# A change to a kernel

A Trainium2 kernel in raw Bass. Each change is traced through the code before it is run; then its result is given, and at the end why.

## The inputs

From the reference program:

~~~python
kernel_name = 'mk_prb_d2_jaxref_r8_3534d8'
~~~

The reference program's inputs, by name, type and shape:

~~~text
L0_attn_inputs: float32 [8, 1024, 128]
L0_attn_key_param_tokens: float32 [512, 128]
L0_attn_value_param_tokens: float32 [512, 128]
L0_ffn_norm_scale: float32 [128]
L0_ffn_wg: float32 [128, 16]
L0_ffn_bg: float32 [16]
L0_ffn_w1: float32 [16, 128, 256]
L0_ffn_b1: float32 [16, 256]
L0_ffn_w2: float32 [16, 128, 128]
L0_ffn_b2: float32 [16, 128]
L1_attn_Wq: float32 [128, 128]
L1_attn_Wk: float32 [128, 128]
L1_attn_Wv: float32 [128, 128]
L1_attn_Wb: float32 [128, 4]
L1_attn_conv_q_w: float32 [128, 1, 4]
L1_attn_conv_k_w: float32 [128, 1, 4]
L1_attn_conv_v_w: float32 [128, 1, 4]
L1_attn_rms_w: float32 [32]
L1_attn_Wo: float32 [128, 128]
L1_ffn_w_gate: float32 [352, 128]
L1_ffn_w_up: float32 [352, 128]
L1_ffn_w_down: float32 [128, 352]
~~~

## The kernel

This version passes the check below. Parts that the changes do not touch are left out, as marked.

~~~python
import math
from contextlib import ExitStack
import numpy as np
import concourse.bass as bass
from concourse import mybir
F32 = mybir.dt.float32
F32R = mybir.dt.float32r
BF16 = mybir.dt.bfloat16
I32 = mybir.dt.int32
ALU = mybir.AluOpType
ACT = mybir.ActivationFunctionType
AX = mybir.AxisListType.X
P = 128
BATCH, SEQ, DIM = 8, 1024, 128
TOKENS = BATCH * SEQ
TILE = 512
SUBS = TILE // P
TILES = TOKENS // TILE
# ... lines 19 to 25 left out
HEADS, HD = 4, 32
TAPS = 4
CH = 32
# ... lines 29 to 32 left out
GROUPS = SEQ // GROUP
# ... lines 34 to 40 left out
        self.eng, self.sem, self.base, self.n = eng, sem, base, 0
# ... lines 42 to 45 left out
def wait_free(eng, sem, t, per_tile, depth=2):
    if isinstance(t, int) and t < depth:
        return
    eng.wait_ge(sem, (t - (depth - 1)) * per_tile)
def wait_landed(eng, sems, t, u, per_tile):
    eng.wait_ge(sems[u], (t // 2 + 1) * per_tile)
# ... lines 52 to 58 left out
def sweep(eng, tiles, stages, straight_steps=0):
    most = max(lag for lag, _ in stages)
    first = max(most + 2 + (most % 2), straight_steps)
    def straight(s):
        for lag, stage in stages:
            if 0 <= s - lag < tiles:
                stage(s - lag, (s - lag) % 2)
    for s in range(first):
        straight(s)
    with eng.Fori(first // 2, tiles // 2) as i:
        for u in range(2):
            for lag, stage in stages:
                stage(2 * i + (u - lag), (u - lag) % 2)
    for s in range(tiles, tiles + most):
        straight(s)
# ... lines 74 to 106 left out
def tile_of(ap, t, u):
    half = slice(GROUPS // 2 * u, GROUPS // 2 * u + GROUPS // 2)
    return ap[half, :, bass.ds(t // 2 * GROUP, GROUP)].rearrange("g p t -> p g t")
def by_group(ap):
    return ap.rearrange("p (g t) -> p g t", t=GROUP)
def broadcast_rows(ap, rows):
    return ap.rearrange("(a n) -> a n", a=1).to_broadcast([rows, ap.shape[0]])
def two_blocks_kernel(nc, x, key, value, norm_scale, wg, bg, w1, b1, w2, b2,
                      Wq, Wk, Wv, Wb, conv_q, conv_k, conv_v, rms_w, Wo, w_gate, w_up, w_down, out):
    with ExitStack() as ctx:
# ... lines 117 to 120 left out
        w = dict(
            setup_sems=[],
            late=ctx.enter_context(nc.semaphore("late_loads")),
# ... lines 124 to 147 left out
        kept = dict(
            kq=scratch("kq_scratch", [GROUPS, P, 2, BATCH * GROUP]),
# ... lines 150 to 157 left out
        def first(name, shape, dt=F32):
# ... lines 159 to 170 left out
        with ExitStack() as front:
# ... lines 172 to 175 left out
            with ExitStack() as raw:
                def until_experts(name, shape, dt=F32):
                    return raw.enter_context(nc.sbuf_tensor(name, shape, dt))
# ... lines 179 to 197 left out
def setup_pass(nc, w, x, key, norm_scale, wg, bg, b1, rms_w, Wo, w_gate, w_up, w_down):
    with ExitStack() as ctx:
        def sb(name, shape, dt=F32):
            return ctx.enter_context(nc.sbuf_tensor(name, shape, dt))
        def sem(name):
            w["setup_sems"].append(ctx.enter_context(nc.semaphore(name)))
            return w["setup_sems"][-1]
# ... lines 205 to 209 left out
        ps = [ctx.enter_context(nc.psum_tensor(f"setup_ps{i}", [P, 512], F32)) for i in range(3)]
        loaded = sem("setup_loaded")
        gpsimd_done, filled = sem("setup_gpsimd"), sem("setup_filled")
        chain_sem, turned, taken = sem("setup_chain"), sem("setup_turned"), sem("setup_taken")
# ... lines 214 to 222 left out
        def _(block):
# ... lines 224 to 248 left out
            def _(pool):
# ... lines 250 to 256 left out
                for h in range(HEADS):
                    rows = slice(HD * h, HD * h + HD)
# ... lines 259 to 351 left out
def turn_pass(nc, w, f, x, value, w1, w2, b2, Wq, Wk, Wv, Wb, conv_q, conv_k, conv_v):
    with ExitStack() as ctx:
        def sb(name, shape, dt=F32):
            return ctx.enter_context(nc.sbuf_tensor(name, shape, dt))
        def sem(name):
            w["setup_sems"].append(ctx.enter_context(nc.semaphore(name)))
            return w["setup_sems"][-1]
# ... lines 359 to 363 left out
        inv = [sb(f"inv{i}", [P, SUBS]) for i in range(2)]
# ... lines 365 to 378 left out
        ps_o = ctx.enter_context(nc.psum_tensor("first_o", [P, SUBS, DIM], F32))
# ... lines 380 to 389 left out
        def _(block):
# ... lines 391 to 406 left out
            def _(dve):
# ... lines 408 to 470 left out
                def add(t, u):
# ... lines 472 to 593 left out
def tokens_pass(nc, w, f):
    with ExitStack() as ctx:
        def sb(name, shape, dt=F32):
            return ctx.enter_context(nc.sbuf_tensor(name, shape, dt))
        def sem(name):
            return ctx.enter_context(nc.semaphore(name))
# ... lines 600 to 605 left out
        ps_o = [ctx.enter_context(nc.psum_tensor(f"tok_o{i}", [P, SUBS, DIM], F32)) for i in range(2)]
# ... lines 607 to 611 left out
        at = 2 * FFN
# ... lines 613 to 623 left out
        GATES_FROM = 4
        ROUNDS = max(MIXED_HERE + 2, GATES_FROM + TILES // 2)
        def gate_tiles(s):
            first = 2 * (s - GATES_FROM)
            return (first, first + 1) if 0 <= first < TILES else ()
        @nc_block(nc)
        def _(block):
            @block.vector
            def _(dve):
# ... lines 633 to 672 left out
                def add(n):
# ... lines 674 to 783 left out
def experts_pass(nc, w, f):
    with ExitStack() as ctx:
        def sb(name, shape, dt=F32):
            return ctx.enter_context(nc.sbuf_tensor(name, shape, dt))
        def sem(name):
            return ctx.enter_context(nc.semaphore(name))
# ... lines 790 to 850 left out
        def _(block):
# ... lines 852 to 879 left out
            def _(pe):
# ... lines 881 to 897 left out
                def down_proj(t, parity, e):
                    bank = ps_y[parity].rearrange("p j d -> p (j d)")
                    if single(e):
# ... lines 901 to 903 left out
                        pe.matmul(bank, w["w2"][:, e, :], glu_a[e % 4][:, :], start=(e == 0), stop=False,
                                  skip_group_check=True).then_inc(down, 1)
# ... lines 906 to 913 left out
                    pe.matmul(bank, w2_lo[:, i, :], hi, start=False, stop=(e == E - 1),
                              skip_group_check=True).then_inc(down_split, 1)
# ... lines 916 to 1001 left out
            def _(dve):
# ... lines 1003 to 1020 left out
                def add(t, parity):
# ... lines 1022 to 1041 left out
                def count(t):
                    dve.wait_ge(added, t + 1)
                    for j in range(SUBS):
                        at = bass.ds(SUBS * t + j, 1)
# ... lines 1046 to 1083 left out
def project_pass(nc, w, kept):
    with ExitStack() as ctx:
        def sb(name, shape, dt=F32):
            return ctx.enter_context(nc.sbuf_tensor(name, shape, dt))
        def sem(name):
            return ctx.enter_context(nc.semaphore(name))
        HIST = TAPS - 1
        NT = TILE // CH
# ... lines 1092 to 1101 left out
        silu_k, silu_v = [sb(f"silu_k{i}", [P, TILE]) for i in range(2)], [sb(f"silu_v{i}", [P, TILE]) for i in range(2)]
        tanh_b, beta = [sb(f"tanh_b{i}", [P, TILE]) for i in range(2)], [sb(f"beta{i}", [P, TILE]) for i in range(2)]
        q_rows = sb("q_rows", [P, TILE])
        k_rows = [sb(f"k_rows{i}", [P, TILE]) for i in range(2)]
        sq = [sb(f"sq{k}", [P, TILE]) for k in range(2)]
# ... lines 1107 to 1113 stand in the diff
        stats_chain, stats_ready = sem("stats3_chain"), sem("stats3_ready")
        stats_rooted, stats_shifted = sem("stats3_rooted"), sem("stats3_shifted")
# ... lines 1116 to 1120 left out
        squared, to_square, inverted = sem("squared"), sem("to_square"), sem("n_inverted")
        out_ready, stored = sem("prj_out_ready"), [sem(f"prj_stored{i}") for i in range(2)]
# ... lines 1123 to 1128 left out
        def _(block):
            @block.gpsimd
            def _(pool):
# ... lines 1132 to 1135 left out
                def heads_invert(t, u):
                    pool.wait_ge(head_chain, 4 * t + 1)
                    pool.tensor_tensor(inv[:, :], n2[:, :], w["minus_half"][:, 0:1].to_broadcast([P, NT]), ALU.pow)\
                        .then_inc(inverted, 1)
# ... lines 1140 to 1142 left out
            def _(dve):
# ... lines 1144 to 1146 left out
                def quant_max(t, u):
# ... lines 1148 to 1152 left out
                def quant_scale(t, u):
# ... lines 1154 to 1172 left out
                def quant_subtract(t, u):
                    dve.wait_ge(round_chain, 2 * t + 1)
                    x = xq[u][:, :, :].rearrange(flat)
                    dve.scalar_tensor_tensor(x, q_over[:, :], FP4_SHIFT * FP4_ONE, x, ALU.add, ALU.subtract)\
# ... lines 1177 to 1182 left out
                def heads_turn(t, u):
                    wait_sent(dve, stored, t, u, 64)
                    dve.wait_ge(squashed, 4 * t + 4)
                    if not (isinstance(t, int) and t == 0):
                        dve.wait_ge(out_ready, 2 * t)
# ... lines 1188 to 1195 stand in the diff
                    dve.wait_ge(squared, 2 * t + 1)
                    wait_free(dve, inverted, t, 1, depth=1)
                    dve.tensor_reduce(n2[:, :], sums(0), AX, ALU.add).then_inc(head_chain, 1)
                def sum_q(t, u):
                    dve.wait_ge(squared, 2 * t + 2)
                    dve.tensor_reduce(w["q_norm2"][:, bass.ds(t, 1), :].rearrange("p a n -> p (a n)"), sums(1),
                                      AX, ALU.add).then_inc(head_chain, 1)
                def divide_k(t, u):
                    dve.wait_ge(inverted, t + 1)
                    r = k_rows[u][:, :].rearrange("p (n d) -> p n d", d=HD)
                    dve.tensor_tensor(r, r, inv[:, :].unsqueeze(2).to_broadcast([P, NT, HD]), ALU.mult)\
                       .then_inc(head_chain, 1)
                def back_k(t, u):
# ... lines 1209 to 1211 left out
                    dve.tensor_tensor(kb_out[u][:, :], k_out[u][:, :], beta[u][:, :], ALU.mult)\
                       .then_inc(out_ready, 1)
                def lower_n(t, u):
                    dve.wait_ge(nT_ready, t + 1)
# ... lines 1216 to 1222 stand in the diff
            def _(act):
                for part in (nT_hi[0], nT_lo[0]):
                    act.activation(part[:, 0:HIST], w["ident"][:, 0:HIST], ACT.Copy, scale=0.0).then_inc(no_past, 1)
                def normalise(t, u):
                    if isinstance(t, int) and t == 2:
# ... lines 1228 to 1230 left out
                    for j in range(SUBS):
                        at = bass.ds(SUBS * t + j, 1)
                        act.activation(xn[u][:, j, :], acc[:, at, :].rearrange("p a d -> p (a d)"), ACT.Identity,
                                       scale=w["rs2"][:, at], bias=w["shift"][:, at]).then_inc(xn_ready, 1)
                def square(t, u):
                    for k, rows in enumerate((k_rows[u], q_rows)):
                        act.wait_ge(to_square, 2 * t + k + 1)
                        act.activation(sq[k][:, :], rows[:, :], ACT.Square).then_inc(squared, 1)
# ... lines 1239 to 1247 left out
                def keep_n(t, u):
                    act.wait_ge(n_turned, t + 1)
                    wait_free(act, convolved, t, 4)
                    act.activation(nT_hi[u][:, HIST:], ps_n[:, :], ACT.Copy).then_inc(nT_ready, 1)
# ... lines 1252 to 1282 left out
            def _(pe):
# ... lines 1284 to 1314 left out
                def betas(t, u):
                    if not (isinstance(t, int) and t == 0):
# ... lines 1317 to 1320 left out
                sweep(pe, TILES, [(1, lambda t, u: convolve(t, u, (0,))), (0, turn), (1, turn_q),
                                  (1, lambda t, u: convolve(t, u, (1, 2))), (1, betas)])
            @block.sync
            def _(sp):
                def store_q(t, u):
                    sp.wait_ge(qT_ready, t + 1)
# ... lines 1327 to 1333 stand in the diff
                      .then_inc(stored[u], 16)
                def store_query(t, u):
                    sp.wait_ge(squashed, 4 * t + 1)
                    sp.dma_start(tile_of(kept["kq"][:, :, 1, :], t, u), by_group(q_out[u][:, :]))\
                      .then_inc(query_stored[u], 16)
                sweep(sp, TILES, [(1, store_query), (1, store_q), (2, store)])
                for u in range(2):
                    sp.wait_ge(q_stored[u], 16 * TILES // 2)
                    sp.wait_ge(stored[u], 64 * TILES // 2)
                    sp.wait_ge(query_stored[u], 16 * TILES // 2)
def delta_pass(nc, w, kept):
    with ExitStack() as ctx:
        def sb(name, shape, dt=F32):
            return ctx.enter_context(nc.sbuf_tensor(name, shape, dt))
        def sem(name):
            return ctx.enter_context(nc.semaphore(name))
        def ps(name, shape):
            return ctx.enter_context(nc.psum_tensor(name, shape, F32))
        CG = GROUP // CH
        HB = BATCH // 2
        k_in = [sb(f"k_in{i}", [P, NCH, CH]) for i in range(2)]
# ... lines 1355 to 1392 stand in the diff
        def _(block):
            @block.sync
            def _(sp):
                whole = "p n t -> p (n t)"
                def load_k(g):
                    if g >= 2:
                        sp.wait_ge(grammed, QUARTERS * (g - 1))
# ... lines 1400 to 1426 stand in the diff
            def _(pool):
                fill = Chain(pool, eye_filled, 0)
# ... lines 1429 to 1443 stand in the diff
                            wait_before_product(pe, passed, gram_taken, n - 1)
                        for i in range(8):
                            for rows in heads():
# ... lines 1447 to 1506 stand in the diff
                    for quarter in quarters:
                        act.wait_ge(grammed, QUARTERS * g + quarter + 1)
                        act.activation(lt[:, :, 8 * quarter:8 * quarter + 8].rearrange("p c n -> p n c"),
                                       ps_g[quarter % 2][:, :, 0, :], ACT.Copy).then_inc(lt_copied, 1)
# ... lines 1511 to 1542 stand in the diff
            def _(dve):
                def take_gram(g, quarter):
                    if quarter == 0 and g >= 4:
                        dve.wait_ge(out_done, STEPS * (g - 3))
                    part = slice(8 * quarter, 8 * quarter + 8)
                    dve.wait_ge(lt_copied, QUARTERS * g + quarter + 1)
                    dve.tensor_tensor(ak[g % 4][:, 0, part, :], ps_g[quarter % 2][:, :, 1, :],
                                      w["upper"][:, 1, :].unsqueeze(1).to_broadcast([P, 8, CH]), ALU.mult)\
# ... lines 1551 to 1557 stand in the diff
                def multiply(g, j):
# ... lines 1559 to 1571 stand in the diff
                        multiply(g, j)
                    for g, j in columns:
                        subtract(g, j)
                def turn_t(g):
# ... lines 1576 to 1629 stand in the diff
                    take_gram(0, quarter)
                turn_gram(0)
# ... lines 1632 to 1642 stand in the diff
def finish_pass(nc, w, kept, out):
    with ExitStack() as ctx:
        def sb(name, shape, dt=F32):
            return ctx.enter_context(nc.sbuf_tensor(name, shape, dt))
        def sem(name):
            return ctx.enter_context(nc.semaphore(name))
        def ps(name, shape):
            return ctx.enter_context(nc.psum_tensor(name, shape, F32))
        NT = TILE // CH
        NB = FFN // FP4
        o_in = [sb(f"o_in{i}", [P, TILE]) for i in range(2)]
        x_in = [sb(f"x_in{i}", [P, TILE]) for i in range(2)]
        rows, sq = sb("o_rows", [P, TILE]), sb("o_sq", [P, TILE])
        m2, inv = sb("o_m2", [P, NT]), sb("o_inv", [P, NT])
# ... lines 1657 to 1665 left out
        ps_u = [[ps(f"fin_{a}{i}", [P, 512]) for i in range(2)] for a in "gu"]
        ps_h = [ps(f"fin_h{c}", [P, TILE]) for c in range(3)]
# ... lines 1668 to 1674 stand in the diff
        h_chain, h_ready, h_turned, h_copied = sem("h_chain"), sem("h_ready"), sem("h_turned"), sem("h_copied")
        down, final, stored = sem("ffn_down"), sem("final"), [sem(f"fin_stored{i}") for i in range(2)]
# ... lines 1677 to 1683 left out
        def _(block):
            @block.gpsimd
# ... lines 1686 to 1699 stand in the diff
                def store(t, u):
                    sp.wait_ge(final, t + 1)
                    sp.dma_start(out.rearrange("b s d -> (b s) d").rearrange("(j p) d -> p j d", p=P)
                                 [:, bass.ds(SUBS * t, SUBS), :], result[u][:, :, :]).then_inc(stored[u], 16)
                sweep(sp, TILES, [(0, load), (2, store)])
                for u in range(2):
                    sp.wait_ge(stored[u], 16 * TILES // 2)
            @block.tensor
            def _(pe):
                def up_proj(t, u, subtiles):
                    wait_landed(pe, x_loaded, t, u, 16)
                    for j in subtiles:
                        for a, read, done in ((0, silued, gate_up), (1, up_copied, up)):
                            if not (isinstance(t, int) and t == 0 and j < 2):
# ... lines 1714 to 1725 left out
                def project(t, u):
                    pe.wait_ge(o_ready, t + 1)
# ... lines 1728 to 1730 left out
                    for j in range(SUBS):
# ... lines 1732 to 1735 left out
                        for c, (at, n) in enumerate(FCH):
# ... lines 1737 to 1739 left out
                sweep(pe, TILES, [(2, turn_h), (0, lambda t, u: up_proj(t, u, (0, 1))), (2, project),
                                  (0, lambda t, u: up_proj(t, u, (2, 3)))])
            @block.scalar
            def _(act):
                def silu(t, u, subtiles):
                    wait_free(act, joined, t, 1)
                    for j in subtiles:
                        act.wait_ge(gate_up, SUBS * t + j + 1)
                        act.activation(gated[u][:, j, :], ps_u[0][j % 2][:, 0:FFN], ACT.Silu).then_inc(silued, 1)
# ... lines 1749 to 1756 stand in the diff
                        if c == 0 and not (isinstance(t, int) and t == 0):
                            act.wait_ge(down, t)
                        act.activation(hT[c][0:n, :], ps_h[c][0:n, :], ACT.Copy).then_inc(h_copied, 1)
                def size_h(t, u):
                    for h in range(2):
                        act.wait_ge(h_scaled, 2 * t + h + 1)
                        if not (isinstance(t, int) and t == 0):
# ... lines 1764 to 1768 left out
                def finish(t, u):
                    act.wait_ge(down, t + 1)
                    wait_sent(act, stored, t, u, 16)
                    act.activation(result[u][:, :, :], ps_f[:, :, :], ACT.Copy).then_inc(final, 1)
                act.wait_ge(c_set, 1)
                sweep(act, TILES, [(1, square_o), (2, copy_h), (0, lambda t, u: silu(t, u, (0, 1))),
# ... lines 1775 to 1801 stand in the diff
                    wait_free(dve, h_turned, t, 3)
                    dve.wait_ge(silued, SUBS * (t + 1))
# ... lines 1804 to 1807 left out
                spread = lambda a, h: a.rearrange("p (j g) -> p j g", j=SUBS)[:, 2 * h:2 * h + 2, :].unsqueeze(3)\
                                       .to_broadcast([P, 2, NB, FP4])
                def max_h(t, u):
                    dve.wait_ge(joined, t + 1)
                    if not (isinstance(t, int) and t == 0):
# ... lines 1813 to 1815 left out
                def scale_h(t, u):
# ... lines 1817 to 1838 left out
                def subtract_h(h):
                    def stage(t, u):
                        dve.wait_ge(round_chain, 4 * t + 1 + h)
                        x = half(hid[u], h)
                        dve.scalar_tensor_tensor(x, half(over, h), FP4_SHIFT * FP4_ONE, x, ALU.add, ALU.subtract)\
                           .then_inc(round_chain, 1)
                    return stage
                def multiply_h(h):
                    def stage(t, u):
                        dve.wait_ge(round_chain, 4 * t + 3 + h)
                        dve.wait_ge(h_chain, 4 * t + 4)
# ... lines 1850 to 1856 stand in the diff
_INS = ["L0_attn_inputs", "L0_attn_key_param_tokens", "L0_attn_value_param_tokens", "L0_ffn_norm_scale", "L0_ffn_wg",
        "L0_ffn_bg", "L0_ffn_w1", "L0_ffn_b1", "L0_ffn_w2", "L0_ffn_b2", "L1_attn_Wq", "L1_attn_Wk", "L1_attn_Wv",
# ... lines 1859 to 1873 left out
~~~

## The check

Each version is built for the chip and then run in the instruction-level simulator with its race detector on. The run must end, and the outputs must be finite and agree with the reference within bounds. A version can fail by a data race, a semaphore race, a deadlock, NaN or inf, wrong values, a read of memory that it has not written, or a refusal by the build. The simulator fills memory that was never written with NaN and refuses most reads of bytes that still belong to an earlier tile.

## Change 1, to the kernel above

~~~diff
--- before.py
+++ after.py
@@ -1107,7 +1107,8 @@
         n2, inv = sb("n2", [P, NT]), sb("inv_n", [P, NT])
         k_out = [sb(f"k_out{i}", [P, TILE]) for i in range(2)]
         kb_out, q_out = [sb(f"kb_out{i}", [P, TILE]) for i in range(2)], [sb(f"q_out{i}", [P, TILE]) for i in range(2)]
-        v_out = [sb(f"v_out{i}", [P, TILE]) for i in range(2)]
+        v_cols, v_rows = sb("v_cols", [P, TILE]), [sb(f"v_rows{i}", [P, TILE]) for i in range(2)]
+        v_weighed = sem("v_weighed")
         ps_n = ctx.enter_context(nc.psum_tensor("prj_n", [P, TILE], F32))
         ps_q = ctx.enter_context(nc.psum_tensor("prj_q", [P, TILE], F32))
         ps_k = [ctx.enter_context(nc.psum_tensor(f"prj_{i}", [P, TILE], F32)) for i in range(4)]
@@ -1188,8 +1189,11 @@
                     dve.transpose(k_rows[u][:, :], silu_k[u][:, :]).then_inc(to_square, 1)
                     dve.transpose(q_rows[:, :], q_out[u][:, :]).then_inc(to_square, 1)
                     dve.wait_ge(beta_ready, t + 1)
-                    dve.tensor_tensor(v_out[u][:, :], silu_v[u][:, :], beta[u][:, :], ALU.mult)\
-                       .then_inc(out_ready, 1)
+                    dve.tensor_tensor(v_cols[:, :], silu_v[u][:, :], beta[u][:, :], ALU.mult)\
+                       .then_inc(v_weighed, 1)
+                def turn_v(t, u):
+                    dve.wait_ge(v_weighed, t + 1)
+                    dve.transpose(v_rows[u][:, :], v_cols[:, :]).then_inc(out_ready, 1)
                 def sums(k):
                     return sq[k][:, :].rearrange("p (n d) -> p n d", d=HD)
                 def sum_k(t, u):
@@ -1216,7 +1220,7 @@
                     wait_free(dve, convolved, t, 4)
                     dve.tensor_tensor(nT_lo[u][:, HIST:], ps_n[:, :], nT_hi[u][:, HIST:], ALU.subtract)\
                        .then_inc(nT_lo_ready, 1)
-                sweep(dve, TILES, [(2, heads_turn), (0, quant_max), (2, sum_k), (0, quant_scale), (2, sum_q),
+                sweep(dve, TILES, [(2, heads_turn), (0, quant_max), (2, turn_v), (2, sum_k), (0, quant_scale), (2, sum_q),
                                    (0, quant_invert), (0, quant_divide), (0, lower_n), (0, quant_add),
                                    (0, quant_subtract), (0, quant_multiply), (2, divide_k), (2, back_k)])
             @block.scalar
@@ -1327,7 +1331,7 @@
                     sp.dma_start(kept["xq"][:, bass.ds(TILE * t, TILE)], qT[u][:, :]).then_inc(q_stored[u], 16)
                 def store(t, u):
                     sp.wait_ge(out_ready, 2 * t + 2)
-                    sp.dma_start(tile_of(kept["v"], t, u), by_group(v_out[u][:, :])).then_inc(stored[u], 16)
+                    sp.dma_start(tile_of(kept["v"], t, u), by_group(v_rows[u][:, :])).then_inc(stored[u], 16)
                     sp.dma_start(tile_of(kept["k"], t, u), by_group(k_out[u][:, :])).then_inc(stored[u], 16)
                     sp.dma_start(tile_of(kept["kr"], t, u), by_group(k_rows[u][:, :])).then_inc(stored[u], 16)
                     sp.dma_start(tile_of(kept["kq"][:, :, 0, :], t, u), by_group(kb_out[u][:, :]))\
@@ -1355,38 +1359,35 @@
         kq_in = [sb(f"kq_in{i}", [P, 2, NCH, CH]) for i in range(4)]
         v_in = [sb(f"v_in{i}", [P, NCH, CH]) for i in range(2)]
         lt = sb("lt", [P, CH, NCH])
-        lower = [sb(f"lower{i}", [P, CH, CH]) for i in range(2)]
-        tinv = [sb(f"tinv{i}", [P, CH, CH]) for i in range(2)]
+        lower = [sb(f"lower{i}", [P, CH, CH]) for i in range(3)]
+        tinv = [sb(f"tinv{i}", [P, CH, CH]) for i in range(3)]
         prod = [sb(f"solve_prod{i}", [P, CH, CH]) for i in range(2)]
         tt = [sb(f"tt{i}", [P, NCH, CH]) for i in range(2)]
         ak = [sb(f"ak{i}", [P, 2, NCH, CH]) for i in range(4)]
         o_buf = [sb(f"o_buf{i}", [P, NCH, CH]) for i in range(2)]
-        S = [sb(f"S{h}", [P, HB, HD]) for h in range(2)]
         ST = [sb(f"ST{h}", [P, HB, HD]) for h in range(2)]
-        rT = [sb(f"rT{h}", [P, HB, CH]) for h in range(2)]
-        r = [sb(f"r{h}", [P, HB, CH]) for h in range(2)]
+        r = [sb(f"r{h}", [P, HB, HD]) for h in range(2)]
         mid = [sb(f"mid{h}", [P, HB, HD]) for h in range(2)]
         ps_g = [ps(f"dl_g{i}", [P, 8, 2, CH]) for i in range(2)]
-        ps_s = [ps(f"dl_s{h}", [P, HB, 128]) for h in range(2)]
-        ps_m = [ps(f"dl_m{h}", [P, HB, CH]) for h in range(2)]
-        idle_in, ps_idle, idle_set = sb("idle_in", [P, 512], BF16), ps("dl_idle", [P, 512]), sem("idle_set")
+        ps_rm = [ps(f"dl_rm{h}", [P, 2, 2 * HB, HD]) for h in range(2)]
+        ps_r = [ps_rm[h][:, 0, 0:HB, :] for h in range(2)]
+        ps_m = [ps_rm[h][:, 1, 0:HB, :] for h in range(2)]
+        ps_o = [ps(f"dl_o{h}", [P, 4 * HB, HD]) for h in range(2)]
+        ps_st = [ps(f"dl_st{h}", [P, 4 * HB, HD]) for h in range(2)]
         k_loaded, v_loaded = [sem(f"dl_k_loaded{i}") for i in range(2)], [sem(f"dl_v_loaded{i}") for i in range(2)]
+        kr_loaded = [sem(f"dl_kr_loaded{i}") for i in range(2)]
         grammed, gram_taken, lt_copied = sem("grammed"), sem("gram_taken"), sem("lt_copied")
         l_turned, eyed, solve = sem("l_turned"), sem("eyed"), [sem(f"solve{i}") for i in range(2)]
         t_ready, zeroed, passed = sem("t_ready"), sem("dl_zeroed"), sem("dl_passed")
-        read_s, rt_ready, r_ready = sem("read_s"), sem("rt_ready"), sem("r_ready")
-        mid_done, mid_ready, out_done = sem("mid_done"), sem("mid_ready"), sem("out_done")
-        s_added, st_ready, o_copied, o_stored = sem("s_added"), sem("st_ready"), sem("o_copied"), [sem(f"o_stored{i}") for i in range(2)]
+        read_k, read_q, r_ready = sem("read_k"), sem("read_q"), sem("r_ready")
+        mid_done, mid_ready, st_done, out_done = sem("mid_done"), sem("mid_ready"), sem("st_done"), sem("out_done")
+        st_ready, o_copied, o_stored = sem("st_ready"), sem("o_copied"), [sem(f"o_stored{i}") for i in range(2)]
         eye, eye_filled = sb("eye", [P, CH, CH]), sem("eye_filled")
         STEPS = 2 * CG
         QUARTERS = 4
-        HALF = 11
+        HALF = 15
         SOLVE = 2 * (CH - 1)
-        ALONE_AT = {1: 3, 2: 1, 5: 3, 6: 1, 7: 1}
-        TAKE_AT = {1: 0, 3: 1, 5: 2, 7: 3}
-        PAIRS_AT = {9: 4, 10: 1, 11: 1, 13: 4, 14: 1}
-        LAST_AT = {k: (3, 1, 1)[k % 4 - 1] for k in range(16) if k % 4}
-        GRAM_PLACES = {0: (0,), 1: (1,), 2: (2,), 3: (3,)}
+        GRAM_AT = {1: (0,), 2: (1, 2), 3: (3,)}
         def heads():
             return [slice(HD * h, HD * h + HD) for h in range(HEADS)]
         @nc_block(nc)
@@ -1400,27 +1401,28 @@
                     sp.dma_start(k_in[g % 2][:, :, :].rearrange(whole), kept["k"][g, :, :])\
                       .then_inc(k_loaded[g % 2], 16)
                     if g >= 4:
-                        sp.wait_ge(read_s, STEPS * (g - 3))
+                        sp.wait_ge(read_q, STEPS * (g - 3))
                     sp.dma_start(kq_in[g % 4][:, :, :, :].rearrange("p a n t -> p a (n t)"), kept["kq"][g, :, :, :])\
                       .then_inc(k_loaded[g % 2], 16)
                     if g >= 4:
                         sp.wait_ge(out_done, STEPS * (g - 3))
                     sp.dma_start(ak[g % 4][:, 1, :, :].rearrange(whole), kept["kr"][g, :, :])\
-                      .then_inc(k_loaded[g % 2], 16)
+                      .then_inc(kr_loaded[g % 2], 16)
                 def load_v(g):
                     if g >= 2:
-                        sp.wait_ge(rt_ready, STEPS * (g - 1))
+                        sp.wait_ge(r_ready, STEPS * (g - 1))
                     sp.dma_start(v_in[g % 2][:, :, :].rearrange(whole), kept["v"][g, :, :])\
                       .then_inc(v_loaded[g % 2], 16)
                 load_k(0)
                 load_k(1)
                 load_v(0)
                 load_k(2)
+                load_k(3)
                 for g in range(GROUPS):
                     if g + 1 < GROUPS:
                         load_v(g + 1)
-                    if g + 3 < GROUPS:
-                        load_k(g + 3)
+                    if g + 4 < GROUPS:
+                        load_k(g + 4)
                 for u in range(2):
                     sp.wait_ge(o_stored[u], 16 * GROUPS // 2)
             @block.gpsimd
@@ -1429,15 +1431,13 @@
                 fill.step(pool.memset(eye[:, :, :], 0.0))
                 fill.step(pool.affine_select(out=eye[:, :, :], in_=eye[:, :, :], compare_op=ALU.not_equal, fill=1.0,
                                              base=0, pattern=[[1, CH], [-1, CH]], channel_multiplier=0))
-                pool.memset(idle_in[:, :], 0.0).then_inc(idle_set, 1)
                 for h in range(2):
-                    pool.memset(S[h][:, :, :], 0.0).then_inc(zeroed, 1)
                     pool.memset(ST[h][:, :, :], 0.0).then_inc(zeroed, 1)
             @block.tensor
             def _(pe):
                 def gram(g, quarters):
                     if quarters[0] == 0:
-                        pe.wait_ge(k_loaded[g % 2], 48 * (g // 2 + 1))
+                        pe.wait_ge(k_loaded[g % 2], 32 * (g // 2 + 1))
                     for quarter in quarters:
                         n = QUARTERS * g + quarter
                         if n >= 2:
@@ -1447,60 +1447,56 @@
                                 mm = pe.matmul(ps_g[quarter % 2][rows, i, :, :], k_in[g % 2][rows, 8 * quarter + i, :],
                                                kq_in[g % 4][rows, :, 8 * quarter + i, :], start=True, stop=True)
                         mm.then_inc(grammed, 1)
-                def stay_awake(times):
-                    for _ in range(times):
-                        pe.matmul(ps_idle[:, :], idle_in[:, 0:P], idle_in[:, :], start=True, stop=True)
+                def products(h, c, out, stationary, moving, start):
+                    for b in range(HB):
+                        n = (HB * h + b) * CG + c
+                        for rows in heads():
+                            mm = pe.matmul(out[rows, b, :], stationary[rows, n, :], moving[rows, b, :],
+                                           start=start and b == 0, stop=b == HB - 1, skip_group_check=True)
+                    return mm
                 def scan(g):
-                    def while_waiting(place):
-                        stay_awake(3 if place % 2 else 2)
-                        if g + 2 < GROUPS and place in GRAM_PLACES:
-                            gram(g + 2, GRAM_PLACES[place])
+                    kq, rows_k, inverse = kq_in[g % 4], ak[g % 4], tt[g % 2]
                     for c in range(CG):
                         at = [g * STEPS + 2 * c + h for h in range(2)]
+                        first = g == 0 and c == 0
                         for h in range(2):
-                            if g == 0 and c == 0:
-                                pe.wait_ge(zeroed, 4)
+                            if first:
+                                pe.wait_ge(zeroed, 2)
                             else:
                                 pe.wait_ge(st_ready, at[h] - 1)
+                            products(h, c, ps_r[h], kq[:, 0, :, :], ST[h], True)\
+                                .then_inc(read_k, 1)
+                        for h in range(2):
+                            if not first:
                                 wait_before_product(pe, passed, o_copied, at[h] - 1)
-                            for b in range(HB):
-                                n = (HB * h + b) * CG + c
-                                for rows in heads():
-                                    mm = pe.matmul(ps_s[h][rows, b, 0:64], ST[h][rows, b, :], kq_in[g % 4][rows, :, n, :],
-                                                   start=(b == 0), stop=False, skip_group_check=True)
-                            mm.then_inc(read_s, 1)
-                        while_waiting(2 * c)
+                            products(h, c, ps_o[h], kq[:, 1, :, :], ST[h], True)\
+                                .then_inc(read_q, 1)
+                        if g + 3 < GROUPS and c in GRAM_AT:
+                            gram(g + 3, GRAM_AT[c])
                         if c == 0:
                             pe.wait_ge(t_ready, g + 1)
+                            pe.wait_ge(kr_loaded[g % 2], 16 * (g // 2 + 1))
                         for h in range(2):
                             wait_before_product(pe, passed, r_ready, at[h] + 1)
-                            for b in range(HB):
-                                n = (HB * h + b) * CG + c
-                                for rows in heads():
-                                    mm = pe.matmul(ps_m[h][rows, b, :], tt[g % 2][rows, n, :], r[h][rows, b, :],
-                                                   start=True, stop=True)
-                            mm.then_inc(mid_done, 1)
-                        stay_awake(2)
+                            products(h, c, ps_m[h], inverse, r[h], True)\
+                                .then_inc(mid_done, 1)
                         for h in range(2):
                             wait_before_product(pe, passed, mid_ready, at[h] + 1)
-                            for b in range(HB):
-                                n = (HB * h + b) * CG + c
-                                for rows in heads():
-                                    mm = pe.matmul(ps_s[h][rows, b, 32:96], mid[h][rows, b, :], ak[g % 4][rows, :, n, :],
-                                                   start=False, stop=(b == HB - 1), skip_group_check=True)
-                            mm.then_inc(out_done, 1)
-                        while_waiting(2 * c + 1)
-                pe.wait_ge(idle_set, 1)
-                gram(0, range(QUARTERS))
-                gram(1, range(QUARTERS))
+                            products(h, c, ps_st[h], rows_k[:, 1, :, :], mid[h],
+                                     first).then_inc(st_done, 1)
+                        for h in range(2):
+                            products(h, c, ps_o[h], rows_k[:, 0, :, :], mid[h], False)\
+                                .then_inc(out_done, 1)
+                for g in range(3):
+                    gram(g, range(QUARTERS))
                 for g in range(GROUPS):
                     scan(g)
             @block.scalar
             def _(act):
                 def set_eye(g):
-                    if g >= 2:
-                        act.wait_ge(t_ready, g - 1)
-                    act.activation(tinv[g % 2][:, :, :], eye[:, :, :], ACT.Copy).then_inc(eyed, 1)
+                    if g >= 3:
+                        act.wait_ge(t_ready, g - 2)
+                    act.activation(tinv[g % 3][:, :, :], eye[:, :, :], ACT.Copy).then_inc(eyed, 1)
                 def copy_gram(g, quarters):
                     if quarters[0] == 0 and g >= 1:
                         act.wait_ge(l_turned, g)
@@ -1511,32 +1507,36 @@
                 def scan(g):
                     if g >= 2:
                         act.wait_ge(o_stored[g % 2], 16 * (g // 2))
-                    if g + 2 < GROUPS:
-                        set_eye(g + 2)
+                    if g + 3 < GROUPS:
+                        set_eye(g + 3)
                     for c in range(CG):
                         at = [g * STEPS + 2 * c + h for h in range(2)]
-                        if g + 2 < GROUPS and 2 * c in GRAM_PLACES:
-                            copy_gram(g + 2, GRAM_PLACES[2 * c])
+                        if g + 3 < GROUPS and c in GRAM_AT:
+                            copy_gram(g + 3, GRAM_AT[c])
                         for h in range(2):
                             act.wait_ge(mid_done, at[h] + 1)
                             if not (g == 0 and c == 0):
                                 act.wait_ge(out_done, at[h] - 1)
-                            act.activation(mid[h][:, :, :], ps_m[h][:, :, :], ACT.Copy).then_inc(mid_ready, 1)
+                            act.activation(mid[h][:, :, :], ps_m[h], ACT.Copy).then_inc(mid_ready, 1)
                         for h in range(2):
-                            act.wait_ge(s_added, at[h] + 1)
+                            act.wait_ge(st_done, at[h] + 1)
+                            act.wait_ge(read_q, at[h] + 1)
+                            act.activation(ST[h][:, :, :], ps_st[h][:, 0:HB, :], ACT.Copy).then_inc(st_ready, 1)
+                        for h in range(2):
+                            act.wait_ge(out_done, at[h] + 1)
                             chunks = o_buf[g % 2][:, :, :].rearrange("p (b c) t -> p b c t", c=CG)
-                            act.activation(chunks[:, HB * h:HB * h + HB, c, :], ps_s[h][:, :, 32:64], ACT.Copy)\
+                            act.activation(chunks[:, HB * h:HB * h + HB, c, :], ps_o[h][:, 0:HB, :], ACT.Copy)\
                                .then_inc(o_copied, 1)
-                        if g + 2 < GROUPS and 2 * c + 1 in GRAM_PLACES:
-                            copy_gram(g + 2, GRAM_PLACES[2 * c + 1])
                     act.wait_ge(o_copied, STEPS * (g + 1))
                     act.dma_start(kept["o"][g, :, :], o_buf[g % 2][:, :, :].rearrange("p n t -> p (n t)"))\
                        .then_inc(o_stored[g % 2], 16)
                 act.wait_ge(eye_filled, 2)
                 set_eye(0)
+                copy_gram(0, range(QUARTERS))
                 set_eye(1)
-                copy_gram(0, range(QUARTERS))
+                set_eye(2)
                 copy_gram(1, range(QUARTERS))
+                copy_gram(2, range(QUARTERS))
                 for g in range(GROUPS):
                     scan(g)
             @block.vector
@@ -1551,7 +1551,7 @@
                        .then_inc(gram_taken, 1)
                 def turn_gram(g):
                     dve.wait_ge(lt_copied, QUARTERS * (g + 1))
-                    dve.transpose(lower[g % 2][:, :, :].rearrange("p c i -> p (c i)"),
+                    dve.transpose(lower[g % 3][:, :, :].rearrange("p c i -> p (c i)"),
                                   lt[:, :, :].rearrange("p c n -> p (c n)")).then_inc(l_turned, 1)
                     dve.wait_ge(l_turned, g + 1)
                     dve.wait_ge(eyed, g + 1)
@@ -1559,13 +1559,13 @@
                     m, n = j + 1, CH - 1 - j
                     if j > 0:
                         dve.wait_ge(solve[g % 2], SOLVE * (g // 2) + 2 * j)
-                    dve.tensor_tensor(prod[g % 2][:, m:, 0:m], lower[g % 2][:, m:, j:m].to_broadcast([P, n, m]),
-                                      tinv[g % 2][:, j:m, 0:m].to_broadcast([P, n, m]), ALU.mult)\
+                    dve.tensor_tensor(prod[g % 2][:, m:, 0:m], lower[g % 3][:, m:, j:m].to_broadcast([P, n, m]),
+                                      tinv[g % 3][:, j:m, 0:m].to_broadcast([P, n, m]), ALU.mult)\
                        .then_inc(solve[g % 2], 1)
                 def subtract(g, j):
                     m = j + 1
                     dve.wait_ge(solve[g % 2], SOLVE * (g // 2) + 2 * j + 1)
-                    dve.tensor_tensor(tinv[g % 2][:, m:, 0:m], tinv[g % 2][:, m:, 0:m], prod[g % 2][:, m:, 0:m],
+                    dve.tensor_tensor(tinv[g % 3][:, m:, 0:m], tinv[g % 3][:, m:, 0:m], prod[g % 2][:, m:, 0:m],
                                       ALU.subtract).then_inc(solve[g % 2], 1)
                 def eliminate(*columns):
                     for g, j in columns:
@@ -1576,54 +1576,35 @@
                     dve.wait_ge(solve[g % 2], SOLVE * (g // 2 + 1))
                     if g >= 2:
                         dve.wait_ge(mid_done, STEPS * (g - 1))
-                    dve.transpose(tt[g % 2][:, :, :].rearrange("p n i -> p i n"), tinv[g % 2][:, :, :])\
+                    dve.transpose(tt[g % 2][:, :, :].rearrange("p n i -> p i n"), tinv[g % 3][:, :, :])\
                        .then_inc(t_ready, 1)
                 def residue(g, c, h):
                     at = g * STEPS + 2 * c + h
-                    dve.wait_ge(read_s, at + 1)
+                    dve.wait_ge(read_k, at + 1)
                     if c == 0 and h == 0:
                         dve.wait_ge(v_loaded[g % 2], 16 * (g // 2 + 1))
                     if not (g == 0 and c == 0):
-                        dve.wait_ge(r_ready, at - 1)
                         dve.wait_ge(mid_done, at - 1)
                     v = v_in[g % 2][:, :, :].rearrange("p (b c) t -> p b c t", c=CG)[:, HB * h:HB * h + HB, c, :]
-                    dve.tensor_tensor(rT[h][:, :, :], v, ps_s[h][:, :, 0:32], ALU.subtract).then_inc(rt_ready, 1)
-                    dve.wait_ge(rt_ready, at + 1)
-                    dve.transpose(r[h][:, :, :].rearrange("p b v -> p (b v)"),
-                                  rT[h][:, :, :].rearrange("p b c -> p (b c)")).then_inc(r_ready, 1)
-                def update(g, c, h):
-                    at = g * STEPS + 2 * c + h
-                    dve.wait_ge(out_done, at + 1)
-                    if g == 0 and c == 0:
-                        dve.wait_ge(zeroed, 4)
-                    else:
-                        dve.wait_ge(st_ready, at - 1)
-                    dve.tensor_tensor(S[h][:, :, :], S[h][:, :, :], ps_s[h][:, :, 64:96], ALU.add)\
-                       .then_inc(s_added, 1)
-                    dve.wait_ge(s_added, at + 1)
-                    dve.transpose(ST[h][:, :, :].rearrange("p b v -> p (b v)"),
-                                  S[h][:, :, :].rearrange("p b d -> p (b d)")).then_inc(st_ready, 1)
+                    dve.tensor_tensor(r[h][:, :, :], v, ps_r[h], ALU.subtract).then_inc(r_ready, 1)
                 def scan(g):
-                    late, soon = g + 1, g + 2
-                    alone = iter(range(HALF, CH - 1))
-                    beside = iter(range(HALF))
-                    for k in range(4 * CG):
-                        if k % 4 < 2:
-                            residue(g, k // 4, k % 2)
-                        else:
-                            update(g, k // 4, k % 2)
-                        if soon < GROUPS:
-                            for _ in range(ALONE_AT.get(k, 0)):
-                                eliminate((late, next(alone)))
-                            if k in TAKE_AT:
-                                take_gram(soon, TAKE_AT[k])
-                                if TAKE_AT[k] == QUARTERS - 1:
-                                    turn_gram(soon)
-                            for _ in range(PAIRS_AT.get(k, 0)):
-                                eliminate((late, next(alone)), (soon, next(beside)))
-                        elif late < GROUPS:
-                            for _ in range(LAST_AT.get(k, 0)):
-                                eliminate((late, next(alone)))
+                    late, soon, next_gram = g + 1, g + 2, g + 3
+                    second = iter(range(HALF, CH - 1))
+                    first = iter(range(HALF))
+                    for c in range(CG):
+                        for h in range(2):
+                            residue(g, c, h)
+                        if late < GROUPS:
+                            for i in range(4):
+                                if soon < GROUPS and 4 * c + i < HALF:
+                                    eliminate((late, next(second)), (soon, next(first)))
+                                else:
+                                    eliminate((late, next(second)))
+                        if next_gram < GROUPS and c in GRAM_AT:
+                            for quarter in GRAM_AT[c]:
+                                take_gram(next_gram, quarter)
+                    if next_gram < GROUPS:
+                        turn_gram(next_gram)
                     if late < GROUPS:
                         turn_t(late)
                 for quarter in range(QUARTERS):
@@ -1632,11 +1613,16 @@
                 for j in range(QUARTERS):
                     eliminate((0, j))
                     take_gram(1, j)
+                eliminate((0, QUARTERS))
                 turn_gram(1)
+                start = QUARTERS + 1
                 for j in range(HALF):
-                    eliminate((0, QUARTERS + j), (1, j))
-                for j in range(QUARTERS + HALF, CH - 1):
+                    eliminate((0, start + j), (1, j))
+                for j in range(start + HALF, CH - 1):
                     eliminate((0, j))
+                    if j - start - HALF < QUARTERS:
+                        take_gram(2, j - start - HALF)
+                turn_gram(2)
                 turn_t(0)
                 for g in range(GROUPS):
                     scan(g)
@@ -1668,7 +1654,7 @@
         ps_f = ps("fin_f", [P, SUBS, DIM])
         o_loaded = [sem(f"o_loaded{i}") for i in range(2)]
         x_loaded = [sem(f"x_in_loaded{i}") for i in range(2)]
-        turned, squared, inverted = sem("o_turned"), sem("o_squared"), sem("o_inverted")
+        divided, squared, inverted = sem("o_divided"), sem("o_squared"), sem("o_inverted")
         o_chain, o_ready, up, silued, joined = sem("o_chain"), sem("o_ready"), sem("ffn_up"), sem("silued"), sem("joined")
         gate_up, up_copied = sem("ffn_gate_up"), sem("up_copied")
         h_scaled, h_sized, h_over, c_set = sem("h_scaled"), sem("h_sized"), sem("h_over_ready"), sem("c_set")
@@ -1686,14 +1672,14 @@
             def _(pool):
                 pool.memset(minus_c[:, :], -FP4_SHIFT * FP4_ONE).then_inc(c_set, 1)
                 def invert_o(t, u):
-                    pool.wait_ge(o_chain, 3 * t + 2)
+                    pool.wait_ge(o_chain, 2 * t + 2)
                     pool.tensor_tensor(inv[:, :], m2[:, :], w["minus_half"][:, 0:1].to_broadcast([P, NT]), ALU.pow).then_inc(inverted, 1)
                 sweep(pool, TILES, [(1, invert_o)])
             @block.sync
             def _(sp):
                 def load(t, u):
                     cols = bass.ds(TILE * t, TILE)
-                    wait_free(sp, turned, t, 1)
+                    wait_free(sp, divided, t, 1)
                     sp.dma_start(by_group(o_in[u][:, :]), tile_of(kept["o"], t, u)).then_inc(o_loaded[u], 16)
                     wait_free(sp, up, t, SUBS)
                     sp.dma_start(x_in[u][:, :], kept["xq"][:, cols]).then_inc(x_loaded[u], 16)
@@ -1749,8 +1735,10 @@
                         act.wait_ge(up, SUBS * t + j + 1)
                         act.activation(lifted[u][:, j, :], ps_u[1][j % 2][:, 0:FFN], ACT.Copy).then_inc(up_copied, 1)
                 def square_o(t, u):
-                    act.wait_ge(turned, t + 1)
-                    act.activation(sq[:, :], rows[:, :], ACT.Square).then_inc(squared, 1)
+                    wait_landed(act, o_loaded, t, u, 16)
+                    if not (isinstance(t, int) and t == 0):
+                        act.wait_ge(o_chain, 2 * t - 1)
+                    act.activation(sq[:, :], o_in[u][:, :], ACT.Square).then_inc(squared, 1)
                 def copy_h(t, u):
                     for c, (at, n) in enumerate(FCH):
                         act.wait_ge(h_turned, 3 * t + c + 1)
@@ -1775,27 +1763,24 @@
                                    (1, size_h), (2, finish), (0, lambda t, u: silu(t, u, (2, 3)))])
             @block.vector
             def _(dve):
-                def turn_o(t, u):
-                    wait_landed(dve, o_loaded, t, u, 16)
-                    if not (isinstance(t, int) and t == 0):
-                        dve.wait_ge(o_ready, t)
-                    dve.transpose(rows[:, :], o_in[u][:, :]).then_inc(turned, 1)
                 def sum_o(t, u):
-                    dve.wait_ge(turned, t + 1)
                     dve.wait_ge(squared, t + 1)
+                    wait_free(dve, inverted, t, 1, depth=1)
                     dve.tensor_reduce(m2[:, :], sq[:, :].rearrange("p (n d) -> p n d", d=HD), AX, ALU.add)\
                        .then_inc(o_chain, 1)
                 def mean_o(t, u):
-                    dve.wait_ge(o_chain, 3 * t + 1)
+                    dve.wait_ge(o_chain, 2 * t + 1)
                     dve.scalar_tensor_tensor(m2[:, :], w["q_norm2"][:, bass.ds(t, 1), :].rearrange("p a n -> p (a n)"),
                                              EPS * HD * HD, m2[:, :], ALU.mult, ALU.add).then_inc(o_chain, 1)
                 def divide_o(t, u):
                     dve.wait_ge(inverted, t + 1)
-                    r = rows[:, :].rearrange("p (n d) -> p n d", d=HD)
-                    dve.tensor_tensor(r, r, inv[:, :].unsqueeze(2).to_broadcast([P, NT, HD]), ALU.mult)\
-                       .then_inc(o_chain, 1)
+                    if not (isinstance(t, int) and t == 0):
+                        dve.wait_ge(o_ready, t)
+                    by_head = "p (n d) -> p n d"
+                    dve.tensor_tensor(rows[:, :].rearrange(by_head, d=HD), o_in[u][:, :].rearrange(by_head, d=HD),
+                                      inv[:, :].unsqueeze(2).to_broadcast([P, NT, HD]), ALU.mult).then_inc(divided, 1)
                 def back_o(t, u):
-                    dve.wait_ge(o_chain, 3 * t + 3)
+                    dve.wait_ge(divided, t + 1)
                     wait_free(dve, down, t, 1)
                     dve.transpose(oN[u][:, :], rows[:, :]).then_inc(o_ready, 1)
                 def join(t, u):
@@ -1850,7 +1835,7 @@
                         x = half(hid[u], h).rearrange(groups, k=FP4)
                         dve.tensor_tensor(x, x, spread(h_scale[:, :], h), ALU.mult).then_inc(h_ready, 1)
                     return stage
-                sweep(dve, TILES, [(1, turn_o), (1, join), (1, sum_o), (1, max_h), (1, mean_o), (1, scale_h),
+                sweep(dve, TILES, [(1, join), (1, sum_o), (1, max_h), (1, mean_o), (1, scale_h),
                                    (1, invert_h), (1, divide_h(0)), (1, divide_h(1)), (1, negate_h),
                                    (1, divide_o), (1, back_o), (1, add_h(0)), (1, add_h(1)),
                                    (1, subtract_h(0)), (1, subtract_h(1)), (1, multiply_h(0)), (1, multiply_h(1))])
~~~

### Trace

1. Hunks in order.
 - Project: `v_out` becomes `v_cols` plus `v_rows[2]`, with new semaphore `v_weighed` and new stage `turn_v`; `store` sends `v_rows`.
 - Delta allocations: `lower` and `tinv` go to 3 buffers. `S`, `rT`, `ps_s` and the idle matmul go. `ps_rm`, `ps_o` and `ps_st` come in. `kr_loaded[2]`, `read_k`, `read_q` and `st_done` are new.
 - Delta sync: the `kr` load moves from `k_loaded` to `kr_loaded`, and loads run one group further ahead (`load_k(3)`, `g + 4`).
 - Delta PE: operands are swapped so outputs are [token, v], the state accumulates in `ps_st`, grams run at `g + 3`, and the k wait is 32.
 - Delta ACT: copies `ps_st` to `ST`. Delta DVE: `residue` is one subtract, and eliminations are rescheduled.
 - Finish: `turn_o` goes, squares and divisions read `o_in`, and `o_chain` counts 2 per tile.

2. Project, `turn_v`. The product increments `v_weighed`, and `dve.wait_ge(v_weighed, t + 1)` precedes the transpose, so the same-engine read is fenced. `out_ready` still rises twice per tile (`turn_v`, `back_k`). Overwriting `v_cols` in tile t follows `dve.wait_ge(out_ready, 2 * t)`, which covers the transpose of t-1. Overwriting `v_rows[u]` follows `wait_sent(dve, stored, t, u, 64)` in `heads_turn`. The 32x32 blocks give [token, v] per head and chunk, the layout `k_rows` already has.

3. Constants for delta. `second` spans 15..30, which is 16 columns, and is taken 4 times per c, so CG = 4. Then GROUP = 128, GROUPS = 8, STEPS = 8, NCH = 32 and HB = 4.

4. PSUM size. `ps_g` is 8·2·32 = 512 fp32, one bank each. `ps_rm` is 2·8·32 = 512, and `ps_o` and `ps_st` are 16·32 = 512. With two of each, that is 8 banks of 8. The finish pass also shows 4 + 3 + 1 = 8, so no persistent PSUM tensor stands in the way.

5. Written bits. Can `ps_r` and `ps_m` sharing a bank spoil each other? The Trainium skill's PSUM page says the first-matmul flag clears the bits of the whole bank on the written quadrants, leaving data alone. `ps_r` is finished, and read by `residue`, before `wait_before_product(pe, passed, r_ready, at[h] + 1)`, so clearing its bits loses nothing. Within `products`, b = 0 starts and b = 1..3 find clear bits and overwrite. `ps_o` starts with the q product and the later call has start False, so it adds. `ps_st` starts only when `first` and adds for the rest of the run; nothing else uses that bank. `skip_group_check=True` stands on all of them.

6. Bank overlap. The next `ps_r` write waits `st_ready` at[h]-1. For at = 2 that is 1, the ST copy of step 0 on h = 0, which ACT makes after reading both `ps_m`. `ps_st` is rewritten only after that same wait. `ps_o` is rewritten after `o_copied` at[h]-1. The body of `wait_before_product` is left out.

7. Algebra. Stationary kb [d, t] and moving ST [d, v] give [t, v]; `v_in` is now [t, v], so `r` is right without a transpose. The k rows [t, d] with mid [t, v] give [d, v], the ST increment. The output is [t, v], which finish now expects without `turn_o`.

8. SBUF reuse in the scan. `mid` waits `out_done` at-1, and the earlier `st_done` product is ahead of it on PE. `r` waits `mid_done` at-1. `ST` waits `st_done` and `read_q`. `ST` is zeroed by two memsets, and the wait is 2.

9. Solver. Prologue: group 0 runs columns 0..3, 4, 5..19, 20..30; group 1 runs 0..14; grams of 2 are taken at j = 20..23. Scan(0): group 1 runs 15..30 and group 2 runs 0..14. `solve[0]` stands at 62 when group 2 begins, which matches its base. `tinv[g % 3]` is reset by `set_eye(g + 3)` after `t_ready` g+1. Counts close through the last group.

10. Deadlock? At loop g, SP issues `load_v(g + 1)` before waiting for scan(g) in `load_k(g + 4)`, whose data are first wanted in scan(g + 1), c = 1. Gram quarter 2 at c = 2 needs quarter 0 taken, which DVE does at c = 1. No cycle appears.

11. Load semaphores. `k_loaded[0]` gets 32 from group 0; `load_k(2)` waits `grammed` 4, and gram(0) waited `k_loaded[0]` ≥ 32. That stays ordered. What of `kr_loaded`? Formerly the kr DMA was among the 48 that gram(g) awaited, so `grammed` proved it had landed. Now gram waits 32 and says nothing about kr. The only kr wait is in scan: `pe.wait_ge(kr_loaded[g % 2], 16 * (g // 2 + 1))`.

12. First trip. SP issues kr(0) into `ak[0]`, +16 on `kr_loaded[0]`. After `grammed` ≥ 4 it issues kr(2) into `ak[2]`, +16 on the same semaphore; the `out_done` wait applies only for g ≥ 4. PE in scan(0) waits `kr_loaded[0]` ≥ 16. Is kr(0) complete before kr(2) is issued? `grammed` depends on k(0) and kq(0) only, and SP waits on no kr semaphore. Both can be in flight, and kr(2) can supply increments toward 16 while part of kr(0) is missing.

13. Does the shared SP queue order them? The Trainium skill's DMA page says completion is not FIFO per issuing engine, and that two in-flight DMAs on one semaphore can satisfy a wait before the first has landed. So no.

14. Middle trip. kr(4) needs `out_done` ≥ 8, the end of scan(0). PE waits for kr(2), `kr_loaded[0]` ≥ 32, only at scan(2). kr(4) may again run beside kr(2). Same for odd groups: kr(3) waits `grammed` 8 while kr(1) is unawaited until scan(1). The hazard holds through kr(7). Two semaphores serve four `ak` buffers.

15. Finish. `square_o` waits the landing and `o_chain` 2t-1, which is `sum_o(t-1)`. `m2` is guarded by `inverted`. `inv` is rewritten after `o_chain` 2t+2, beyond DVE's own wait on `divided` in `back_o(t-1)`. `o_in` is released by `divided`, which follows the square. This closes.

16. Weighing. Arithmetic, PSUM flags, slots and progress hold on the printed lines. The kr waits are a structural fault: a wait of 16 that increments of kr(0) or kr(2) can meet, with nothing ordering them. Ordinary timing would probably still give right values, but the race detector should report a semaphore race on `kr_loaded` first; a data race on `ak` is the secondary form of the same fault.

Verdict before the run: it fails with a semaphore race (chance of passing: 15 in 100).

### Result

The version passed the check. It also gave the right result on a Trainium2 chip.

## Why change 1 passed

A near version failed with a data race:

~~~text
PsumBankConflict: PSUM bank conflict (core 0): Activation READ(dl_st) and the earlier PE WRITE(dl_st) both use PSUM bank 6, partitions 0-31, and nothing orders them: the earlier instruction is PE instruction #4112 and engine Activation is only synchronized with PE instructions through #4099.
Prior Instruction I-8349 :  PE Matmult out=[dt.float32@dl_st_set+224:[[512, 32], [1, 32]]] in=[dt.float32@mid1_set+96:[[128, 32], [1, 32]], dt.float32@ak0_set+1920:[[2048, 32], [1, 32]]] start_tensor_calc=False stop_tensor_calc=True tile_size=(32, 32) tile_position=(0, 0) 
[cut]
~~~

From that version to this one:

~~~diff
--- before.py
+++ after.py
@@ -1374,5 +1374,5 @@
         ps_m = [ps_rm[h][:, 1, 0:HB, :] for h in range(2)]
         ps_o = [ps(f"dl_o{h}", [P, 4 * HB, HD]) for h in range(2)]
-        ps_st = ps("dl_st", [P, 4, HB, HD])
+        ps_st = [ps(f"dl_st{h}", [P, 4 * HB, HD]) for h in range(2)]
         k_loaded, v_loaded = [sem(f"dl_k_loaded{i}") for i in range(2)], [sem(f"dl_v_loaded{i}") for i in range(2)]
         kr_loaded = [sem(f"dl_kr_loaded{i}") for i in range(2)]
@@ -1483,6 +1483,6 @@
                         for h in range(2):
                             wait_before_product(pe, passed, mid_ready, at[h] + 1)
-                            products(h, c, ps_st[:, h, :, :], rows_k[:, 1, :, :], mid[h],
-                                     first and h == 0).then_inc(st_done, 1)
+                            products(h, c, ps_st[h], rows_k[:, 1, :, :], mid[h],
+                                     first).then_inc(st_done, 1)
                         for h in range(2):
                             products(h, c, ps_o[h], rows_k[:, 0, :, :], mid[h], False)\
@@ -1522,5 +1522,5 @@
                             act.wait_ge(st_done, at[h] + 1)
                             act.wait_ge(read_q, at[h] + 1)
-                            act.activation(ST[h][:, :, :], ps_st[:, h, :, :], ACT.Copy).then_inc(st_ready, 1)
+                            act.activation(ST[h][:, :, :], ps_st[h][:, 0:HB, :], ACT.Copy).then_inc(st_ready, 1)
                         for h in range(2):
                             act.wait_ge(out_done, at[h] + 1)
~~~

The riskiest new access is ACT reading the state while PE still accumulates. The near version kept both halves in one tensor, `ps_st = ps("dl_st", [P, 4, HB, HD])`. After the h = 0 products, `st_done` released `ps_st[:, 0, :, :]` to ACT while PE ran h = 1. The message shows that pair in PSUM bank 6: PE writes `dl_st` at offset 224 from `mid1`. With HB = 4 that is (4 + 3)·32, the last h = 1 slot. The columns differ, but the PSUM page's rule is bank × quadrant, and the message applies the same rule.

Here `ps_st = [ps(f"dl_st{h}", [P, 4 * HB, HD]) for h in range(2)]` fills a bank per half (16·32 fp32 = 2 KiB). While ACT copies `ps_st[0]`, PE writes `ps_st[1]`. ACT reads `ps_st[1]` after `act.wait_ge(st_done, at[h] + 1)`. PE rewrites a half only after `pe.wait_ge(st_ready, at[h] - 1)` in the next chunk. The start flag changed accordingly from `first and h == 0` to `first`, so each bank's group is started once.

The trace in hindsight. Step 11 broke: "Now gram waits 32 and says nothing about kr". Step 13 used the non-FIFO rule but omitted the same DMA page's statement that a semaphore write is strongly ordered after every earlier write from its SDMA engine. Before `scan(0)`, `gram(2)` waits `k_loaded[0]` ≥ 64, the full count of groups 0 and 2. kr(0) was issued before k(2) on the same SP queue. If both spread over the same 16 engines, as 128-partition tiles do, kr(0)'s data and increments have landed by then. Likewise `gram(4)` waits 96 before `scan(2)`. Groups 6 and 7 need no such help: their kr wait of 64 is the semaphore's whole total. Steps 12 and 14 are right that kr(2) can overlap kr(0), and kr(3) can overlap kr(1), but wrong that PE's wait is exposed. By the same rule step 14 is also wrong that kr(4) may run beside kr(2) and that the hazard holds through kr(7): kr(4) waits `out_done` ≥ 8, and PE reaches that only after `gram(3)` in `scan(0)` has waited for `k_loaded[1]` ≥ 64, whose loads of group 3 were issued after kr(2). Step 16's "with nothing ordering them" falls with these. That the checker reasons this way is likely, not shown.

Step 6 covered the `ps_st` rewrite but never asked what PE writes during ACT's read, the near version's fault.

To carry over. When a DMA gets its own semaphore, check whether a full-count wait on a later DMA of the same queue and the same 16 engines already proves it landed. When one engine reads half of a PSUM accumulator while PE fills the other half, check that the halves lie in different banks.
